# A change to a kernel

A Trainium2 kernel in raw Bass. Each change is traced through the code before it is run; then its result is given, and at the end why.

## The inputs

From the reference program:

~~~python
kernel_name = 'mk_xattn_ffn_d1_seqx_r4_3efd0d'
~~~

The reference program's inputs, by name, type and shape:

~~~text
x: float32 [8, 256, 256]
ctx_1024: float32 [8, 120, 256]
L0_xattn_Wq: float32 [256, 1024]
L0_xattn_bq: float32 [1024]
L0_xattn_Wk: float32 [256, 1024]
L0_xattn_bk: float32 [1024]
L0_xattn_Wv: float32 [256, 1024]
L0_xattn_bv: float32 [1024]
L0_xattn_Wo: float32 [1024, 256]
L0_xattn_bo: float32 [256]
L0_ffn_clip_x: float32 [1]
L0_ffn_clip_down: float32 [1]
L0_ffn_w_gate: float32 [704, 256]
L0_ffn_w_up: float32 [704, 256]
L0_ffn_w_down: float32 [256, 704]
~~~

## The kernel

This version passes the check below. Parts that the changes do not touch are left out, as marked.

~~~python
from contextlib import ExitStack
import concourse.bass as bass
from concourse import mybir
P = 128
B, SQ, DM = 8, 256, 256
SK = 120
H, D = 16, 64
I = 704
KT = DM // P
PAIRS = B // 2
SLOTS = H // 2
QT = SQ // P
TP = 2 * QT
PT = TP * P
NT = B * QT
IT = (I + P - 1) // P
ILAST = I - (IT - 1) * P
CH = NT // TP
WSCALE = 8.0
SOFTMAX_SCALE = D ** -0.5 / (WSCALE * WSCALE)
MASKED = -1.0e30
QMAX = 127.0
ROUND = 1.5 * 2.0 ** 23
EPS = 1e-5
WCHUNKS = 4
WC = H * D // WCHUNKS
OUT_LAG = 5
HALF = SLOTS // 2
def build(nc, x, ctx_in, Wq, bq, Wk, bk, Wv, bv, Wo, bo, clip_x, clip_down, w_gate, w_up, w_down, out):
    f32, f16, bf16 = mybir.dt.float32, mybir.dt.float16, mybir.dt.bfloat16
    ALU, ACT, X = mybir.AluOpType, mybir.ActivationFunctionType, mybir.AxisListType.X
    ds = bass.ds
    with ExitStack() as stack:
        def sem(name):
            return stack.enter_context(nc.semaphore(name))
        def sb(name, shape, dt, scope=stack):
            return scope.enter_context(nc.sbuf_tensor(name, shape, dt))
        x_sb = sb("x_sb", [P, NT, DM], f32)
        ident = sb("ident", [P, P], f32)
# ... lines 40 to 45 left out
        bq_sb = sb("bq_sb", [P, SLOTS], f32)
# ... lines 47 to 74 left out
        W16 = {n: [sb(f"{n}_{part}", [P, KT, H * D], f16, attn) for part in ("hi", "lo")] for n in ("Wq", "Wk", "Wv")}
        Wo_f = sb("Wo_f", [P, SLOTS, DM], f32, attn)
        Wo16 = [sb(f"Wo_{part}", [P, SLOTS, DM], f16, attn) for part in ("hi", "lo")]
        bv_wide = sb("bv_wide", [P, SLOTS, P], f32, attn)
        xh = sb("xh", [P, TP, DM], f32, attn)
        xT = [sb(f"xT_{part}", [P, KT, NT * P], f16, attn) for part in ("hi", "lo")]
# ... lines 81 to 91 left out
        oT = [sb(f"oT_{part}", [P, SLOTS, PT], f16, attn) for part in ("hi", "lo")]
        stage = ExitStack()
        Wstage = {n: sb(f"{n}_stage", [P, KT, H * D], f32, stage) for n in ("Wq", "Wk", "Wv")}
# ... lines 95 to 114 left out
        banks = [stack.enter_context(nc.psum_tensor(f"bank{n}", [P, 512], f32)) for n in range(8)]
# ... lines 116 to 118 left out
        A_bank = banks[6]
        C_bank = banks[7]
# ... lines 121 to 125 left out
        w_scaled, w_hi, wq_lo, wkv_lo, wo_hi, wo_lo = sem("w_scaled"), sem("w_hi"), sem("wq_lo"), sem("wkv_lo"), sem("wo_hi"), sem("wo_lo")
# ... lines 127 to 134 left out
        aux_done, aux_hi, aux_lo = sem("aux_done"), sem("aux_hi"), sem("aux_lo")
        q_done, q_hi, q_lo = sem("q_done"), sem("q_hi"), sem("q_lo")
        kv_done, kv_hi, kv_lo = sem("kv_done"), sem("kv_hi"), sem("kv_lo")
# ... lines 138 to 147 left out
        o_done = [sem("o_done0"), sem("o_done1")]
        ot_done, ot_hi, ot_lo = sem("ot_done"), sem("ot_hi"), sem("ot_lo")
        out_done, out_added = sem("out_done"), sem("out_added")
# ... lines 151 to 159 left out
        block = stack.enter_context(nc.Block())
        def exists(it, j, d):
            return not (is_first(it) and j + d < 0) and not (
                isinstance(it, int) and it == PAIRS - 1 and j + d >= SLOTS)
        def slot_no(it, j, d):
            return it * SLOTS + (j + d)
        def first(it, j, d, n=1):
            return is_first(it) and j + d < n
        def out_tile(it, j):
            n = j - OUT_LAG
            return it * SLOTS + n, n // SLOTS, n % TP, (n % SLOTS) // TP
        def has_out(it, j):
            n = j - OUT_LAG
            return not (isinstance(it, int) and it == 0 and n < 0) and not (
                isinstance(it, int) and it == PAIRS - 1 and n >= SLOTS)
        def has_next_pair(it):
            return not (isinstance(it, int) and it == PAIRS - 1)
        AUX_STEPS = {3: 0, 4: 1, 5: 2}
        WT_STEPS = {2: ("gate", 0), 3: ("gate", 1), 4: ("up", 0), 5: ("up", 1), 6: ("down", 0), 7: ("down", 1)}
        X_bank = banks[2]
        def is_last(it):
            return isinstance(it, int) and it == PAIRS - 1
        def is_first(it):
            return isinstance(it, int) and it == 0
        def finishes(it, j):
            _, off, t, half = out_tile(it, j)
            return (off, t) if has_out(it, j) and half == 1 else None
        def run_steps(eng, step):
            for j in range(-2, SLOTS):
                step(0, j)
            with eng.Fori(1, PAIRS - 1) as it:
                for j in range(SLOTS):
                    step(it, j)
            for j in range(SLOTS + OUT_LAG):
                step(PAIRS - 1, j)
        SECOND_LN = 5
        def is_pair0(pair):
            return isinstance(pair, int) and pair == 0
        def tile_of(tensor, row):
            return tensor[:, ds(row, 1), :].rearrange("p a d -> p (a d)")
        def n_q(it, j):
            return slot_no(it, j, 2) + 1
        def int_view(name):
            if name == "down":
                return w_int[name][:, :].rearrange("p (t n) -> p t n", t=KT)[:, :, 0:I]
            return w_int[name][:, :].rearrange("p (t n) -> p t n", t=IT)
        def xq_bank(g):
            return banks[4 + g % 2][:, :].bitcast(bf16)
        def h_half(g):
            return h[:, g // 2].rearrange("p i t -> p (i t)")[:, (g % 2) * (IT * PT // 2):(g % 2 + 1) * (IT * PT // 2)]
        @block.sync
        def _(sp):
# ... lines 212 to 229 left out
            with nc.sync.Fori(1, PAIRS) as pair:
                sp.wait_ge(aux_done, pair * 3)
                sp.dma_start(ctx_sb[:, :, :], ctx_v[:, ds(pair * 2, 2), :]).then_inc(ctx_in_s, 16)
            out_v = out.rearrange("b (t p) d -> p (b t) d", p=P)
            for t in range(NT // 2):
# ... lines 235 to 238 left out
        def _(pool):
            count = [0]
            def link(ins):
                count[0] += 1
                ins.then_inc(pool_chain, 1)
                pool.wait_ge(pool_chain, count[0])
# ... lines 245 to 256 left out
            def first_rstd(tiles, nth):
                pool.wait_ge(stats_done, nth)
                link(nc.gpsimd.tensor_scalar(xveps[:, tiles], xmv[:, tiles, 1], EPS, None, ALU.add))
                nc.gpsimd.tensor_tensor(xrstd[:, tiles], xveps[:, tiles], minus_half[:, tiles], ALU.pow).then_inc(rstd_done, 1)
            def second_rstd(pair):
                pool.wait_ge(mv_done, pair + 1)
                pool.sem_inc(pool_waited, 1)
                nc.gpsimd.tensor_scalar(veps[:, :], mv[:, :, 1], EPS, None, ALU.add).then_inc(veps_done, 1)
                pool.wait_ge(veps_done, pair + 1)
                nc.gpsimd.tensor_tensor(rstd[:, :], veps[:, :], minus_half[:, 0:TP], ALU.pow).then_inc(pool_rstd, 1)
            def add_bias(pair):
                pool.wait_ge(bo_done, 1)
                pool.wait_ge(ln_done, pair + 1)
                xs = x_sb[:, ds(pair * TP, TP), :]
                nc.gpsimd.tensor_tensor(xs, xs, bo_all[:, :].unsqueeze(1).broadcast_to((P, TP, DM)),
                                        ALU.add).then_inc(xb_done, 1)
            def weights_low(c):
                cols = slice(c * WC, (c + 1) * WC)
                for i, n in ((1, "Wk"), (2, "Wv")):
                    pool.wait_ge(w_hi, 3 * c + i + 1)
                    nc.gpsimd.tensor_tensor(W16[n][1][:, :, cols], Wstage[n][:, :, cols], W16[n][0][:, :, cols],
                                            ALU.subtract).then_inc(wkv_lo, 1)
            first_rstd(slice(0, TP), 1)
            weights_low(0)
            def step(it, j):
                if exists(it, j, 1):
                    n, ring = slot_no(it, j, 1), (j + 1) % 2
                    if first(it, j, 1):
                        pool.wait_ge(consts_done, 5)
                    for hd in range(2):
                        pool.wait_ge(exp_done[hd], n + 1)
                        if not first(it, j, 1, 2):
                            pool.wait_ge(t_done[hd], n - 1)
                        nc.gpsimd.tensor_tensor(prob16[:, ring, hd, 0], prob[:, ring, hd],
                                                ones[:, 0:SK].unsqueeze(1).broadcast_to((P, 4, SK)),
                                                ALU.mult).then_inc(split_hi[hd], 1)
                        pool.wait_ge(split_hi[hd], n + 1)
                        nc.gpsimd.tensor_tensor(prob16[:, ring, hd, 1], prob[:, ring, hd], prob16[:, ring, hd, 0],
                                                ALU.subtract).then_inc(split_lo[hd], 1)
                if is_first(it) and j == -1:
                    first_rstd(slice(TP, NT), 2)
                if is_first(it) and j in (-2, 0, 2):
                    weights_low(j // 2 + 2)
                if is_first(it) and j == 3:
                    add_bias(0)
                if has_next_pair(it) and j == 4:
                    add_bias(it + 1)
                if not is_first(it) and j == SECOND_LN:
                    second_rstd(it - 1)
                if is_last(it) and j in (0, 1, 2):
                    pool.wait_ge(wscale_done, 1)
                    w, at, tiles, width = ((wg_f, 0, IT, DM), (wu_f, IT, IT, DM), (wd_f, 2 * IT, KT, I))[j]
                    for i in range(tiles):
                        last = nc.gpsimd.tensor_scalar(w[:, i, 0:width], w[:, i, 0:width], wrecip[:, at + i:at + i + 1],
                                                       ROUND, ALU.mult, ALU.add)
                    last.then_inc(wround_done, 1)
# ... lines 313 to 323 left out
        def _(act):
            act.wait_ge(bias_in, 16 * 6)
            nc.scalar.activation(clip_exp[:, :], clips[:, :], ACT.Exp, scale=-1.0).then_inc(clip_exp_done, 1)
            def aux(n, what, pair, bank=X_bank):
                act.wait_ge(aux_done, n + 1)
                if what < 2:
                    nc.scalar.activation(xT[0][:, what, ds(pair * PT, PT)], bank[:, :], ACT.Copy).then_inc(aux_hi, 1)
                else:
                    nc.scalar.activation(cT[0][:, :, :], bank[:, 0:KT * 2 * SK].rearrange("p (t n) -> p t n", t=KT),
                                         ACT.Copy).then_inc(aux_hi, 1)
            def weights_hi(c):
                act.wait_ge(w_in[c], 48)
                cols = slice(c * WC, (c + 1) * WC)
                nc.scalar.activation(W16["Wq"][0][:, :, cols], Wstage["Wq"][:, :, cols], ACT.Copy,
                                     scale=WSCALE).then_inc(w_hi, 1)
                for i, n in ((1, "Wk"), (2, "Wv")):
                    nc.scalar.activation(Wstage[n][:, :, cols], Wstage[n][:, :, cols], ACT.Copy, scale=WSCALE).then_inc(w_scaled, 1)
                for i, n in ((1, "Wk"), (2, "Wv")):
                    act.wait_ge(w_scaled, 2 * c + i)
                    nc.scalar.activation(W16[n][0][:, :, cols], Wstage[n][:, :, cols], ACT.Copy).then_inc(w_hi, 1)
            for what in range(3):
                aux(what, what, 0, banks[2 + what])
            weights_hi(0)
            act.wait_ge(wo_in, 16)
            nc.scalar.activation(Wo16[0][:, :, :], Wo_f[:, :, :], ACT.Copy, scale=WSCALE).then_inc(wo_hi, 1)
            def exps(it, j, hd):
                n, ring = slot_no(it, j, 1), (j + 1) % 2
                act.wait_ge(bias_done[hd], n + 1)
                if not first(it, j, 1, 2):
                    act.wait_ge(split_lo[hd], n - 1)
                for u in range(4):
                    last = nc.scalar.activation(prob[:, ring, hd, u], S_bank[hd][:, u * SK:(u + 1) * SK], ACT.Exp,
                                                bias=exp_bias[:, ring, hd, u:u + 1], scale=SOFTMAX_SCALE)
                last.then_inc(exp_done[hd], 1)
            def step(it, j):
                if exists(it, j, -1):
                    m = slot_no(it, j, -1)
                    act.wait_ge(ot_done, m + 1)
                    nc.scalar.activation(oT[0][:, (j - 1) % SLOTS, :], A_bank[:, :], ACT.Copy).then_inc(ot_hi, 1)
                if has_next_pair(it) and (j - 1) in AUX_STEPS:
                    aux((it + 1) * 3 + AUX_STEPS[j - 1], AUX_STEPS[j - 1], it + 1)
                if exists(it, j, 2):
                    n, ring, slot = slot_no(it, j, 2), j % 2, (j + 2) % SLOTS
                    act.wait_ge(kv_done, n + 1)
                    if first(it, j, 2):
                        act.wait_ge(bias_scaled, 1)
                        act.wait_ge(consts_done, 5)
                    nc.scalar.activation(k[0][:, ring, :], C_bank[:, 0:2 * SK], ACT.Identity, bias=bk_sb[:, slot:slot + 1])
                    nc.scalar.activation(v[0][:, (slot // 2) % 2, slot % 2, :, 0:D],
                                         C_bank[0:SK, 2 * SK:2 * SK + WC].rearrange("p (a d) -> p a d", d=D),
                                         ACT.Copy).then_inc(kv_hi, 1)
                if exists(it, j, 1):
                    exps(it, j, 0)
                if exists(it, j, 0):
                    act.wait_ge(t_done[1], slot_no(it, j, 0) + 1)
                    nc.scalar.activation(probT[:, 1], T_bank[1][0:SK, :].rearrange("p (a u c) -> p a u c", a=2, u=4),
                                         ACT.Copy).then_inc(pT_done[1], 1)
                if exists(it, j, 2):
                    act.wait_ge(q_done, n_q(it, j))
                    nc.scalar.activation(q[0][:, j % 2, :], A_bank[:, :], ACT.Identity,
                                         bias=bq_sb[:, (j + 2) % SLOTS:(j + 2) % SLOTS + 1]).then_inc(q_hi, 1)
                if exists(it, j, 1):
                    exps(it, j, 1)
                if is_first(it) and j in (-2, 0, 2):
                    weights_hi(j // 2 + 2)
                if is_first(it) and j == -1:
                    act.wait_ge(bo_psum, 1)
                    nc.scalar.activation(bo_all[:, :], PV_bank[1][:, 0:DM], ACT.Copy).then_inc(bo_done, 1)
            run_steps(nc.scalar, step)
            act.wait_ge(scale_done, 1)
            for g in range(CH):
                xs = xh2[:, g * TP:(g + 1) * TP, :]
                nc.scalar.activation(xs, xs, ACT.Copy, bias=ROUND, scale=scales[:, 1:2]).then_inc(xr_done, 1)
            act.wait_ge(gscale_done, 1)
            for n in range(CH * IT):
                act.wait_ge(gate_done, n + 1)
                if n >= 2:
                    act.wait_ge(h_done, n - 1)
                nc.scalar.activation(sil[:, n % 2, :], banks[n % 2][:, :], ACT.Silu,
                                     scale=gscale[:, n % IT:n % IT + 1]).then_inc(sil_done, 1)
            act.wait_ge(scale_done, 2)
            for g in range(2 * CH):
                nc.scalar.activation(h_half(g), h_half(g), ACT.Copy, bias=ROUND, scale=scales[:, 3:4]).then_inc(hr_done, 1)
        @block.vector
        def _(dve):
            count = [0]
            def link(ins):
                count[0] += 1
                ins.then_inc(dve_chain, 1)
                dve.wait_ge(dve_chain, count[0])
            def first_stats(t0, t1):
                for t in range(t0, t1):
                    last = nc.vector.bn_stats(xstats[:, t], x_sb[:, t, :])
                link(last)
                for t in range(t0, t1):
                    last = nc.vector.bn_aggr(xmv[:, t], xstats[:, t])
                last.then_inc(stats_done, 1)
            def normalise(pair):
                if is_pair0(pair):
                    dve.wait_ge(rstd_done, 1)
                else:
                    dve.wait_ge(rstd_done, 2)
                    dve.wait_ge(aux_done, 3 * pair)
                for t in range(TP):
                    row = pair * TP + t
                    last = nc.vector.tensor_scalar(xh[:, t, :], tile_of(x_sb, row), tile_of(xmv, row)[:, 0:1],
                                                   xrstd[:, ds(row, 1)], ALU.subtract, ALU.mult)
                last.then_inc(ln_done, 1)
            def aux(n, what, pair, bank=X_bank):
                dve.wait_ge(aux_hi, n + 1)
                if what < 2:
                    nc.vector.tensor_tensor(xT[1][:, what, ds(pair * PT, PT)], bank[:, :],
                                            xT[0][:, what, ds(pair * PT, PT)], ALU.subtract).then_inc(aux_lo, 1)
                else:
                    nc.vector.tensor_tensor(cT[1][:, :, :], bank[:, 0:KT * 2 * SK].rearrange("p (t n) -> p t n", t=KT),
                                            cT[0][:, :, :], ALU.subtract).then_inc(aux_lo, 1)
            def wq_low(c):
                dve.wait_ge(w_hi, 3 * c + 1)
                cols = slice(c * WC, (c + 1) * WC)
                nc.vector.scalar_tensor_tensor(out=W16["Wq"][1][:, :, cols], in0=Wstage["Wq"][:, :, cols], scalar=WSCALE,
                                               in1=W16["Wq"][0][:, :, cols], op0=ALU.mult, op1=ALU.subtract).then_inc(wq_lo, 1)
            dve.wait_ge(x_in[0], 16)
            first_stats(0, TP)
# ... lines 447 to 450 left out
            dve.wait_ge(ident_done, 2)
            nc.vector.tensor_copy(ident16[:, :], ident[:, :]).then_inc(consts_done, 1)
            nc.vector.tensor_copy(identb[:, :], ident[:, :]).then_inc(consts_done, 1)
            for what in range(3):
                aux(what, what, 0, banks[2 + what])
# ... lines 456 to 463 left out
            last.then_inc(bv_wide_done, 1)
            def row_maxima(it, j, hd):
                n, ring = slot_no(it, j, 1), (j + 1) % 2
                dve.wait_ge(s_done[hd], n + 1)
                nc.vector.tensor_reduce(row_max[:, ring, hd], S_bank[hd][:, 0:4 * SK].rearrange("p (u k) -> p u k", u=4),
                                        X, ALU.max).then_inc(max_done[hd], 1)
                dve.wait_ge(max_done[hd], n + 1)
                nc.vector.tensor_scalar(exp_bias[:, ring, hd], row_max[:, ring, hd], -SOFTMAX_SCALE, None,
                                        ALU.mult).then_inc(bias_done[hd], 1)
            def divide(it, j, hd):
                n = slot_no(it, j, 0)
                pv = PV_bank[hd][:, 0:4 * (D + 1)].rearrange("p (u c) -> p u c", u=4)
                dve.wait_ge(pv_done[hd], n + 1)
                nc.vector.reciprocal(rden[:, hd], pv[:, :, D]).then_inc(rden_done[hd], 1)
                dve.wait_ge(rden_done[hd], n + 1)
                nc.vector.tensor_tensor(o[:, :, hd, :], pv[:, :, 0:D], rden[:, hd].unsqueeze(2).broadcast_to((P, 4, D)),
                                        ALU.mult).then_inc(o_done[hd], 1)
            def add_out(it, j):
                n, off, t, half = out_tile(it, j)
                dve.wait_ge(out_done, n + 1)
                if half == 0:
                    dve.wait_ge(xb_done, it + off + 1)
                else:
                    dve.wait_ge(out_added, n - TP + 1)
                row = tile_of(x_sb, (it + off) * TP + t)
                nc.vector.scalar_tensor_tensor(out=row, in0=C_bank[:, 0:DM], scalar=1.0 / WSCALE, in1=row,
                                               op0=ALU.mult, op1=ALU.add).then_inc(out_added, 1)
            def second_stats(it, off, t):
                dve.wait_ge(out_added, (it + off) * SLOTS + TP + t + 1)
                dve.sem_inc(dve_waited, 1)
                nc.vector.bn_stats(stats[:, t], tile_of(x_sb, (it + off) * TP + t)).then_inc(bn2_done, 1)
                if t == TP - 1:
                    dve.wait_ge(bn2_done, (it + off + 1) * TP)
                    dve.sem_inc(dve_waited, 1)
                    for i in range(TP):
                        last = nc.vector.bn_aggr(mv[:, i], stats[:, i])
                    last.then_inc(mv_done, 1)
            def second_normalise(pair):
                dve.wait_ge(pool_rstd, pair + 1)
                for t in range(TP):
                    row = pair * TP + t
                    last = nc.vector.tensor_scalar(tile_of(xh2, row), tile_of(x_sb, row), mv[:, t, 0:1], rstd[:, t:t + 1],
                                                   ALU.subtract, ALU.mult)
                last.then_inc(xh2_done, 1)
            def second_peak(pair):
                dve.wait_ge(xh2_done, pair + 1)
                nc.vector.tensor_reduce(xpeak[:, ds(pair, 1)], xh2[:, ds(pair * TP, TP), :].rearrange("p t d -> p (t d)"), X,
                                        ALU.max, apply_absolute_value=True).then_inc(xpeak_done, 1)
            def weight_work(it, j):
                if is_first(it) and j == 3:
                    dve.wait_ge(ffn_w_in, 16 * 5)
                    nc.vector.memset(wg_f[ILAST:P, IT - 1, :], 1.0).then_inc(pad_done, 1)
                    nc.vector.memset(wu_f[ILAST:P, IT - 1, :], 1.0).then_inc(pad_done, 1)
                    nc.vector.memset(wdT[ILAST:P, IT - 1, :], 0.0).then_inc(pad_done, 1)
                    dve.wait_ge(pad_done, 3)
                if is_first(it) and j in (3, 4, 5):
                    at, w = ((0, wg_f[:, :, :]), (IT, wu_f[:, :, :]), (2 * IT, wd_f[:, :, 0:I]))[j - 3]
                    tiles = KT if j == 5 else IT
                    nc.vector.tensor_reduce(wscale[:, at:at + tiles], w, X, ALU.max, apply_absolute_value=True).then_inc(wmax_done, 1)
                if is_first(it) and j == 6:
                    dve.wait_ge(wmax_done, 3)
                    link(nc.vector.tensor_scalar(wscale[:, :], wscale[:, :], 1.0 / QMAX, None, ALU.mult))
                    nc.vector.reciprocal(wrecip[:, :], wscale[:, :]).then_inc(wscale_done, 1)
                    for i in range(KT):
                        last = nc.vector.tensor_scalar(diag[:, i, :], ident[:, :], wscale[:, 2 * IT + i:2 * IT + i + 1], None, ALU.mult)
                    last.then_inc(diag_done, 1)
                    dve.wait_ge(clip_exp_done, 1)
                    link(nc.vector.tensor_scalar(clip_scale[:, :], clip_exp[:, :], 1.0, None, ALU.add))
                    link(nc.vector.reciprocal(clip_scale[:, :], clip_scale[:, :]))
                    link(nc.vector.tensor_scalar(clip_scale[:, :], clip_scale[:, :], 1.0 / QMAX, None, ALU.mult))
                if is_last(it) and j in (1, 2, 3):
                    dve.wait_ge(wround_done, j)
                    name, w = (("gate", wg_f[:, :, :]), ("up", wu_f[:, :, :]), ("down", wd_f[:, :, 0:I]))[j - 1]
                    nc.vector.tensor_scalar(int_view(name), w, ROUND, None, ALU.subtract).then_inc(wint_done, 1)
            def transposed_weight(it, j):
                if is_last(it) and (j - 1) in WT_STEPS:
                    name, kt = WT_STEPS[j - 1]
                    dve.wait_ge(wT_psum, j - min(WT_STEPS))
                    bank = X_bank[:, :].bitcast(bf16)
                    if name == "down":
                        nc.vector.tensor_copy(wdT[:, 0:IT - 1, kt * P:(kt + 1) * P],
                                              bank[:, 0:(IT - 1) * P].rearrange("p (i c) -> p i c", c=P))
                        nc.vector.tensor_copy(wdT[0:ILAST, IT - 1, kt * P:(kt + 1) * P],
                                              bank[0:ILAST, (IT - 1) * P:IT * P]).then_inc(wT_done, 1)
                    else:
                        dst = wgT if name == "gate" else wuT
                        nc.vector.memset(dst[:, kt, I:IT * P], 0.0)
                        nc.vector.tensor_copy(dst[:, kt, 0:I], bank[:, 0:I]).then_inc(wT_done, 1)
                if is_last(it) and j == max(WT_STEPS) + 2:
                    dve.wait_ge(wds_psum, 1)
                    nc.vector.tensor_copy(wd_scale_all[:, :], X_bank[:, 0:DM]).then_inc(wds_done, 1)
            def step(it, j):
                if exists(it, j, -1):
                    m = slot_no(it, j, -1)
                    dve.wait_ge(ot_hi, m + 1)
                    nc.vector.tensor_tensor(oT[1][:, (j - 1) % SLOTS, :], A_bank[:, :], oT[0][:, (j - 1) % SLOTS, :],
                                            ALU.subtract).then_inc(ot_lo, 1)
                if has_next_pair(it) and (j - 1) in AUX_STEPS:
                    aux((it + 1) * 3 + AUX_STEPS[j - 1], AUX_STEPS[j - 1], it + 1)
                transposed_weight(it, j)
                if exists(it, j, 2):
                    n, ring, slot = slot_no(it, j, 2), j % 2, (j + 2) % SLOTS
                    dve.wait_ge(kv_hi, n + 1)
                    nc.vector.scalar_tensor_tensor(out=k[1][:, ring, :], in0=C_bank[:, 0:2 * SK], scalar=bk_sb[:, slot:slot + 1],
                                                   in1=k[0][:, ring, :], op0=ALU.add, op1=ALU.subtract)
                    nc.vector.tensor_tensor(v[1][:, (slot // 2) % 2, slot % 2, :, 0:D],
                                            C_bank[0:SK, 2 * SK:2 * SK + WC].rearrange("p (a d) -> p a d", d=D),
                                            v[0][:, (slot // 2) % 2, slot % 2, :, 0:D], ALU.subtract).then_inc(kv_lo, 1)
                if exists(it, j, 1):
                    row_maxima(it, j, 0)
                    row_maxima(it, j, 1)
                if exists(it, j, 0):
                    dve.wait_ge(t_done[0], slot_no(it, j, 0) + 1)
                    nc.vector.tensor_copy(probT[:, 0], T_bank[0][0:SK, :].rearrange("p (a u c) -> p a u c", a=2, u=4))\
                        .then_inc(pT_done[0], 1)
                weight_work(it, j)
                if exists(it, j, 0) and not first(it, j, 0, 0):
                    divide(it, j, 0)
                if exists(it, j, 2):
                    dve.wait_ge(q_hi, n_q(it, j))
                    nc.vector.scalar_tensor_tensor(out=q[1][:, j % 2, :], in0=A_bank[:, :],
                                                   scalar=bq_sb[:, (j + 2) % SLOTS:(j + 2) % SLOTS + 1],
                                                   in1=q[0][:, j % 2, :], op0=ALU.add, op1=ALU.subtract).then_inc(q_lo, 1)
                if exists(it, j, 0):
                    divide(it, j, 1)
                if has_out(it, j):
                    add_out(it, j)
                if is_first(it) and j in (-2, 0, 2):
                    wq_low(j // 2 + 2)
                if is_first(it) and j == -2:
                    dve.wait_ge(wo_hi, 1)
                    nc.vector.scalar_tensor_tensor(out=Wo16[1][:, :, :], in0=Wo_f[:, :, :], scalar=WSCALE, in1=Wo16[0][:, :, :],
                                                   op0=ALU.mult, op1=ALU.subtract).then_inc(wo_lo, 1)
                    for p in range(1, PAIRS):
                        dve.wait_ge(x_in[p], 16)
                    first_stats(TP, NT)
                if has_next_pair(it) and j == 1:
                    normalise(it + 1)
                if finishes(it, j):
                    second_stats(it, *finishes(it, j))
                if not is_first(it) and j == SECOND_LN + 1:
                    second_normalise(it - 1)
                if not is_first(it) and j == SECOND_LN + 2:
                    second_peak(it - 1)
            run_steps(nc.vector, step)
            second_normalise(PAIRS - 1)
            second_peak(PAIRS - 1)
            dve.wait_ge(xpeak_done, PAIRS)
            nc.vector.tensor_reduce(peak[:, 0:1], xpeak[:, :], X, ALU.max).then_inc(peak_done, 1)
            def spread_scale(which):
                dve.wait_ge(peak_psum, which + 1)
                link(nc.vector.tensor_reduce(peak_row[:, 2 * which + 1:2 * which + 2], banks[7][0:1, 0:P], X, ALU.max))
                link(nc.vector.tensor_scalar(peak_row[:, 2 * which:2 * which + 1], peak_row[:, 2 * which + 1:2 * which + 2],
                                             clip_scale[:, which:which + 1], None, ALU.mult))
                nc.vector.reciprocal(peak_row[:, 2 * which + 1:2 * which + 2], peak_row[:, 2 * which:2 * which + 1])\
                    .then_inc(prow_done, 1)
                dve.wait_ge(scale_psum, which + 1)
                nc.vector.tensor_copy(scales[:, 2 * which:2 * which + 2], banks[7][:, 0:2]).then_inc(scale_done, 1)
# ... lines 622 to 624 left out
            for g in range(CH + 1):
                if g < CH:
                    dve.wait_ge(xc_done, g + 1)
                    nc.vector.tensor_scalar(xq[:, g * TP:(g + 1) * TP, :], xh2[:, g * TP:(g + 1) * TP, :], ROUND, None,
                                            ALU.subtract).then_inc(xq_done, 1)
                if g:
                    dve.wait_ge(xqT_psum, g)
                    nc.vector.tensor_copy(xqT[:, :, (g - 1) * PT:g * PT],
                                          xq_bank(g - 1).rearrange("p (t n) -> p t n", t=KT)).then_inc(xqT_done, 1)
            def smallest(n):
                dve.wait_ge(h_done, n + 1)
                nc.vector.tensor_reduce(lows[:, n:n + 1], h[:, n // IT, n % IT, :], X, ALU.min,
                                        negate=True).then_inc(low_done, 1)
# ... lines 638 to 652 left out
            def output(n):
                dve.wait_ge(down_done, n + 1)
                ys = y[:, 2 * n:2 * n + 2, :]
                nc.vector.scalar_tensor_tensor(out=ys, in0=banks[n % 4][:, :].rearrange("p (t d) -> p t d", t=2),
                                               scalar=scales[:, 2:3], in1=wd_scale_all[:, :].unsqueeze(1).broadcast_to((P, 2, DM)),
                                               op0=ALU.mult, op1=ALU.mult).then_inc(y_done, 1)
                dve.wait_ge(y_done, n + 1)
                nc.vector.tensor_tensor(ys, ys, x_sb[:, 2 * n:2 * n + 2, :], ALU.add).then_inc(res_done, 1)
            for g in range(2 * CH):
                dve.wait_ge(hc_done, g + 1)
                nc.vector.tensor_scalar(hq[:, g // 2].rearrange("p i t -> p (i t)")[:, (g % 2) * (IT * PT // 2):(g % 2 + 1) * (IT * PT // 2)],
                                        h_half(g), ROUND, None, ALU.subtract).then_inc(hq_done, 1)
                if g % 2 == 0 and g >= 2:
                    output(g - 2)
# ... lines 667 to 670 left out
        def _(pe):
            def three(out_ap, lhs, rhs, start, stop):
                passes = ((0, 0), (0, 1), (1, 0))
                for n, (a, b) in enumerate(passes):
                    last = nc.tensor.matmul(out_ap, lhs(a), rhs(b), start=start and n == 0, stop=stop and n == 2)
                return last
            def aux(n, what, pair, bank=X_bank):
                if what < 2:
                    pe.wait_ge(ln_done, pair + 1)
                    for t in range(TP):
                        last = nc.tensor.transpose(bank[:, t * P:(t + 1) * P], xh[:, t, what * P:(what + 1) * P], ident[:, :])
                else:
                    pe.wait_ge(ctx_in_s, (pair + 1) * 16)
                    for kt in range(KT):
                        for b in range(2):
                            at = (kt * 2 + b) * SK
                            last = nc.tensor.transpose(bank[:, at:at + SK], ctx_sb[:, b, kt * P:(kt + 1) * P],
                                                       ident[0:SK, 0:SK])
                last.then_inc(aux_done, 1)
            pe.wait_ge(ident_done, 2)
            for what in range(3):
                aux(what, what, 0, banks[2 + what])
            pe.wait_ge(bias_in, 16 * 6)
            nc.tensor.transpose(S_bank[1][:, 0:3 * SLOTS], bias_rows[:, :], ident[0:3 * SLOTS, 0:3 * SLOTS]).then_inc(bias_cols, 1)
            pe.wait_ge(aux_lo, 3)
            def step(it, j):
                if exists(it, j, -1):
                    m = slot_no(it, j, -1)
                    for hd in range(2):
                        pe.wait_ge(o_done[hd], m + 1)
                    pe.wait_ge(q_lo, slot_no(it, j, 1) + 1 if exists(it, j, 1) else PAIRS * SLOTS)
                    for t in range(TP):
                        b, qt = t // QT, t % QT
                        last = nc.tensor.transpose(A_bank[:, t * P:(t + 1) * P],
                                                   o[:, qt * 2 + b].rearrange("p h d -> p (h d)"), ident[:, :])
                    last.then_inc(ot_done, 1)
                if exists(it, j, 2):
                    n, slot, off = slot_no(it, j, 2), (j + 2) % SLOTS, (j + 2) // SLOTS
                    cols = slice(slot * P, (slot + 1) * P)
                    if is_first(it):
                        pe.wait_ge(wkv_lo, 2 * (slot // 2) + 2 if off == 0 else 2 * WCHUNKS)
                    if has_out(it, j - 1):
                        pe.wait_ge(out_added, out_tile(it, j - 1)[0] + 1)
                    elif not first(it, j, 2):
                        pe.wait_ge(kv_lo, n)
                    if off:
                        pe.wait_ge(aux_lo, (it + 2) * 3)
                    for kt in range(KT):
                        three(C_bank[:, 0:2 * SK], lambda a: W16["Wk"][a][:, kt, cols],
                              lambda a: cT[a][:, kt, :], kt == 0, kt == KT - 1)
                    b, vcols = slot % 2, slice((slot // 2) * WC, (slot // 2 + 1) * WC)
                    for kt in range(KT):
                        last = three(C_bank[0:SK, 2 * SK:2 * SK + WC], lambda a: cT[a][:, kt, b * SK:(b + 1) * SK],
                                     lambda a: W16["Wv"][a][:, kt, vcols], kt == 0, kt == KT - 1)
                    last.then_inc(kv_done, 1)
                if exists(it, j, 1):
                    n, ring = slot_no(it, j, 1), (j + 1) % 2
                    pe.wait_ge(q_lo, n + 1)
                    pe.wait_ge(kv_lo, n + 1)
                    if first(it, j, 1):
                        pe.wait_ge(consts_done, 5)
                    for hd in range(2):
# ... lines 733 to 743 left out
                        last.then_inc(s_done[hd], 1)
                if exists(it, j, 0):
                    n, ring = slot_no(it, j, 0), j % 2
                    for hd in range(2):
                        pe.wait_ge(split_lo[hd], n + 1)
                        if not first(it, j, 0):
                            pe.wait_ge(pT_done[hd], n)
                        if hd == 0 and has_next_pair(it) and (j - 1) in AUX_STEPS:
                            pe.wait_ge(aux_lo, (it + 1) * 3 + AUX_STEPS[j - 1] + 1)
                        if hd == 0 and is_last(it) and (j - 1) in WT_STEPS:
                            pe.wait_ge(wT_done, j - min(WT_STEPS))
                        for part in range(2):
                            for u in range(4):
                                at = (part * 4 + u) * P
                                last = nc.tensor.transpose(T_bank[hd][0:SK, at:at + P], prob16[:, ring, hd, part, u], ident16[:, :])
                        last.then_inc(t_done[hd], 1)
                if exists(it, j, 2):
                    n, slot, off = slot_no(it, j, 2), (j + 2) % SLOTS, (j + 2) // SLOTS
                    cols = slice(slot * P, (slot + 1) * P)
                    if is_first(it):
                        pe.wait_ge(wq_lo, slot // 2 + 1 if off == 0 else WCHUNKS)
                    if exists(it, j, -1):
                        pe.wait_ge(ot_lo, slot_no(it, j, -1) + 1)
                    elif not first(it, j, 2):
                        pe.wait_ge(q_lo, n)
                    for kt in range(KT):
                        last = three(A_bank[:, :], lambda a: W16["Wq"][a][:, kt, cols],
                                     lambda a: xT[a][:, kt, ds((it + off) * PT, PT)], kt == 0, kt == KT - 1)
                    last.then_inc(q_done, 1)
                if exists(it, j, 0):
                    n = slot_no(it, j, 0)
                    if first(it, j, 0):
                        pe.wait_ge(bo_done, 1)
                    if exists(it, j, 1):
                        pe.wait_ge(kv_lo, slot_no(it, j, 1) + 1)
                    for hd in range(2):
                        pe.wait_ge(pT_done[hd], n + 1)
                        if not first(it, j, 0):
                            pe.wait_ge(o_done[hd], n)
                        for u in range(4):
                            b, head = u % 2, 2 * (j % 2) + hd
                            at = u * (D + 1)
                            last = three(PV_bank[hd][:, at:at + D + 1], lambda a: probT[:, hd, a, u],
                                         lambda a: v[a][:, (j // 2) % 2, b, head, :], True, True)
                        last.then_inc(pv_done[hd], 1)
                if has_out(it, j):
                    n, _, t, half = out_tile(it, j)
                    pe.wait_ge(ot_lo, slot_no(it, j, -2) + 1 if exists(it, j, -2) else PAIRS * SLOTS)
                    if is_first(it) and j == OUT_LAG:
                        pe.wait_ge(wo_lo, 1)
                    if exists(it, j, 2):
                        pe.wait_ge(kv_lo, slot_no(it, j, 2) + 1)
                    else:
                        pe.wait_ge(out_added, n)
                    for i in range(HALF):
                        slot = half * HALF + i
                        last = three(C_bank[:, 0:DM], lambda a: oT[a][:, slot, t * P:(t + 1) * P],
                                     lambda a: Wo16[a][:, slot, :], i == 0, i == HALF - 1)
                    last.then_inc(out_done, 1)
                if is_first(it) and j == -2:
                    pe.wait_ge(bv_wide_done, 1)
                    pe.wait_ge(wo_in, 16)
                    for s in range(SLOTS):
                        nc.tensor.matmul(PV_bank[1][:, 0:DM], bv_wide[:, s, :], Wo_f[:, s, :], start=s == 0, stop=False)
                    nc.tensor.matmul(PV_bank[1][:, 0:DM], ones[0:1, :], bo_row[:, :], start=False, stop=True).then_inc(bo_psum, 1)
                if has_next_pair(it) and j in AUX_STEPS:
                    pe.wait_ge(pT_done[0], slot_no(it, j, 0) + 1)
                    aux((it + 1) * 3 + AUX_STEPS[j], AUX_STEPS[j], it + 1)
                if is_last(it) and j in WT_STEPS:
                    name, kt = WT_STEPS[j]
                    pe.wait_ge(wint_done, ("gate", "up", "down").index(name) + 1)
                    pe.wait_ge(pT_done[0], slot_no(it, j, 0) + 1)
                    bank = X_bank[:, :].bitcast(bf16)
                    for i in range(IT):
# ... lines 818 to 827 left out
            def spread_scale(which):
                pe.wait_ge(peak_done, which + 1)
                nc.tensor.transpose(banks[7][0:1, 0:P], peak[:, which:which + 1], ident[:, :]).then_inc(peak_psum, 1)
                pe.wait_ge(prow_done, which + 1)
                nc.tensor.matmul(banks[7][:, 0:2], ones[0:1, :], peak_row[:, 2 * which:2 * which + 2],
                                 start=True, stop=True).then_inc(scale_psum, 1)
# ... lines 834 to 866 left out
_INS = ['x', 'ctx_1024', 'L0_xattn_Wq', 'L0_xattn_bq', 'L0_xattn_Wk', 'L0_xattn_bk', 'L0_xattn_Wv', 'L0_xattn_bv',
        'L0_xattn_Wo', 'L0_xattn_bo', 'L0_ffn_clip_x', 'L0_ffn_clip_down', 'L0_ffn_w_gate', 'L0_ffn_w_up', 'L0_ffn_w_down']
def kernel(**inputs):
# ... lines 870 to 875 left out
    for name in _INS:
        a = np.ascontiguousarray(inputs[name])
        arrays[f"in_{name}"] = a
        args.append(nc.dram_tensor(f"in_{name}", a.shape, mb.dt.from_np(a.dtype), kind="ExternalInput").ap())
    out = nc.dram_tensor("out", (B, SQ, DM), mb.dt.float32, kind="ExternalOutput").ap()
# ... lines 881 to 884 left out
~~~

## The check

Each version is built for the chip and then run in the instruction-level simulator with its race detector on. The run must end, and the outputs must be finite and agree with the reference within bounds. A version can fail by a data race, a semaphore race, a deadlock, NaN or inf, wrong values, a read of memory that it has not written, or a refusal by the build. The simulator fills memory that was never written with NaN and refuses most reads of bytes that still belong to an earlier tile.

## Change 1, to the kernel above

~~~diff
--- before.py
+++ after.py
@@ -174,7 +174,7 @@
                 isinstance(it, int) and it == PAIRS - 1 and n >= SLOTS)
         def has_next_pair(it):
             return not (isinstance(it, int) and it == PAIRS - 1)
-        AUX_STEPS = {3: 0, 4: 1, 5: 2}
+        AUX_STEPS = {2: 0, 3: 1, 4: 2}
         WT_STEPS = {2: ("gate", 0), 3: ("gate", 1), 4: ("up", 0), 5: ("up", 1), 6: ("down", 0), 7: ("down", 1)}
         X_bank = banks[2]
         def is_last(it):
@@ -356,12 +356,6 @@
                                                 bias=exp_bias[:, ring, hd, u:u + 1], scale=SOFTMAX_SCALE)
                 last.then_inc(exp_done[hd], 1)
             def step(it, j):
-                if exists(it, j, -1):
-                    m = slot_no(it, j, -1)
-                    act.wait_ge(ot_done, m + 1)
-                    nc.scalar.activation(oT[0][:, (j - 1) % SLOTS, :], A_bank[:, :], ACT.Copy).then_inc(ot_hi, 1)
-                if has_next_pair(it) and (j - 1) in AUX_STEPS:
-                    aux((it + 1) * 3 + AUX_STEPS[j - 1], AUX_STEPS[j - 1], it + 1)
                 if exists(it, j, 2):
                     n, ring, slot = slot_no(it, j, 2), j % 2, (j + 2) % SLOTS
                     act.wait_ge(kv_done, n + 1)
@@ -372,18 +366,24 @@
                     nc.scalar.activation(v[0][:, (slot // 2) % 2, slot % 2, :, 0:D],
                                          C_bank[0:SK, 2 * SK:2 * SK + WC].rearrange("p (a d) -> p a d", d=D),
                                          ACT.Copy).then_inc(kv_hi, 1)
+                if has_next_pair(it) and (j - 1) in AUX_STEPS:
+                    aux((it + 1) * 3 + AUX_STEPS[j - 1], AUX_STEPS[j - 1], it + 1)
                 if exists(it, j, 1):
                     exps(it, j, 0)
                 if exists(it, j, 0):
                     act.wait_ge(t_done[1], slot_no(it, j, 0) + 1)
                     nc.scalar.activation(probT[:, 1], T_bank[1][0:SK, :].rearrange("p (a u c) -> p a u c", a=2, u=4),
                                          ACT.Copy).then_inc(pT_done[1], 1)
+                if exists(it, j, -1):
+                    m = slot_no(it, j, -1)
+                    act.wait_ge(ot_done, m + 1)
+                    nc.scalar.activation(oT[0][:, (j - 1) % SLOTS, :], A_bank[:, :], ACT.Copy).then_inc(ot_hi, 1)
+                if exists(it, j, 1):
+                    exps(it, j, 1)
                 if exists(it, j, 2):
                     act.wait_ge(q_done, n_q(it, j))
                     nc.scalar.activation(q[0][:, j % 2, :], A_bank[:, :], ACT.Identity,
                                          bias=bq_sb[:, (j + 2) % SLOTS:(j + 2) % SLOTS + 1]).then_inc(q_hi, 1)
-                if exists(it, j, 1):
-                    exps(it, j, 1)
                 if is_first(it) and j in (-2, 0, 2):
                     weights_hi(j // 2 + 2)
                 if is_first(it) and j == -1:
@@ -553,14 +553,9 @@
                     dve.wait_ge(wds_psum, 1)
                     nc.vector.tensor_copy(wd_scale_all[:, :], X_bank[:, 0:DM]).then_inc(wds_done, 1)
             def step(it, j):
-                if exists(it, j, -1):
-                    m = slot_no(it, j, -1)
-                    dve.wait_ge(ot_hi, m + 1)
-                    nc.vector.tensor_tensor(oT[1][:, (j - 1) % SLOTS, :], A_bank[:, :], oT[0][:, (j - 1) % SLOTS, :],
-                                            ALU.subtract).then_inc(ot_lo, 1)
-                if has_next_pair(it) and (j - 1) in AUX_STEPS:
-                    aux((it + 1) * 3 + AUX_STEPS[j - 1], AUX_STEPS[j - 1], it + 1)
                 transposed_weight(it, j)
+                if exists(it, j, 1):
+                    row_maxima(it, j, 0)
                 if exists(it, j, 2):
                     n, ring, slot = slot_no(it, j, 2), j % 2, (j + 2) % SLOTS
                     dve.wait_ge(kv_hi, n + 1)
@@ -569,25 +564,25 @@
                     nc.vector.tensor_tensor(v[1][:, (slot // 2) % 2, slot % 2, :, 0:D],
                                             C_bank[0:SK, 2 * SK:2 * SK + WC].rearrange("p (a d) -> p a d", d=D),
                                             v[0][:, (slot // 2) % 2, slot % 2, :, 0:D], ALU.subtract).then_inc(kv_lo, 1)
+                if has_next_pair(it) and (j - 1) in AUX_STEPS:
+                    aux((it + 1) * 3 + AUX_STEPS[j - 1], AUX_STEPS[j - 1], it + 1)
                 if exists(it, j, 1):
-                    row_maxima(it, j, 0)
                     row_maxima(it, j, 1)
                 if exists(it, j, 0):
                     dve.wait_ge(t_done[0], slot_no(it, j, 0) + 1)
                     nc.vector.tensor_copy(probT[:, 0], T_bank[0][0:SK, :].rearrange("p (a u c) -> p a u c", a=2, u=4))\
                         .then_inc(pT_done[0], 1)
-                weight_work(it, j)
-                if exists(it, j, 0) and not first(it, j, 0, 0):
-                    divide(it, j, 0)
-                if exists(it, j, 2):
-                    dve.wait_ge(q_hi, n_q(it, j))
-                    nc.vector.scalar_tensor_tensor(out=q[1][:, j % 2, :], in0=A_bank[:, :],
-                                                   scalar=bq_sb[:, (j + 2) % SLOTS:(j + 2) % SLOTS + 1],
-                                                   in1=q[0][:, j % 2, :], op0=ALU.add, op1=ALU.subtract).then_inc(q_lo, 1)
-                if exists(it, j, 0):
-                    divide(it, j, 1)
+                if exists(it, j, -1):
+                    m = slot_no(it, j, -1)
+                    dve.wait_ge(ot_hi, m + 1)
+                    nc.vector.tensor_tensor(oT[1][:, (j - 1) % SLOTS, :], A_bank[:, :], oT[0][:, (j - 1) % SLOTS, :],
+                                            ALU.subtract).then_inc(ot_lo, 1)
                 if has_out(it, j):
                     add_out(it, j)
+                if exists(it, j, 0):
+                    divide(it, j, 0)
+                    divide(it, j, 1)
+                weight_work(it, j)
                 if is_first(it) and j in (-2, 0, 2):
                     wq_low(j // 2 + 2)
                 if is_first(it) and j == -2:
@@ -605,6 +600,11 @@
                     second_normalise(it - 1)
                 if not is_first(it) and j == SECOND_LN + 2:
                     second_peak(it - 1)
+                if exists(it, j, 2):
+                    dve.wait_ge(q_hi, n_q(it, j))
+                    nc.vector.scalar_tensor_tensor(out=q[1][:, j % 2, :], in0=A_bank[:, :],
+                                                   scalar=bq_sb[:, (j + 2) % SLOTS:(j + 2) % SLOTS + 1],
+                                                   in1=q[0][:, j % 2, :], op0=ALU.add, op1=ALU.subtract).then_inc(q_lo, 1)
             run_steps(nc.vector, step)
             second_normalise(PAIRS - 1)
             second_peak(PAIRS - 1)
@@ -694,16 +694,6 @@
             nc.tensor.transpose(S_bank[1][:, 0:3 * SLOTS], bias_rows[:, :], ident[0:3 * SLOTS, 0:3 * SLOTS]).then_inc(bias_cols, 1)
             pe.wait_ge(aux_lo, 3)
             def step(it, j):
-                if exists(it, j, -1):
-                    m = slot_no(it, j, -1)
-                    for hd in range(2):
-                        pe.wait_ge(o_done[hd], m + 1)
-                    pe.wait_ge(q_lo, slot_no(it, j, 1) + 1 if exists(it, j, 1) else PAIRS * SLOTS)
-                    for t in range(TP):
-                        b, qt = t // QT, t % QT
-                        last = nc.tensor.transpose(A_bank[:, t * P:(t + 1) * P],
-                                                   o[:, qt * 2 + b].rearrange("p h d -> p (h d)"), ident[:, :])
-                    last.then_inc(ot_done, 1)
                 if exists(it, j, 2):
                     n, slot, off = slot_no(it, j, 2), (j + 2) % SLOTS, (j + 2) // SLOTS
                     cols = slice(slot * P, (slot + 1) * P)
@@ -757,19 +747,30 @@
                                 at = (part * 4 + u) * P
                                 last = nc.tensor.transpose(T_bank[hd][0:SK, at:at + P], prob16[:, ring, hd, part, u], ident16[:, :])
                         last.then_inc(t_done[hd], 1)
-                if exists(it, j, 2):
-                    n, slot, off = slot_no(it, j, 2), (j + 2) % SLOTS, (j + 2) // SLOTS
-                    cols = slice(slot * P, (slot + 1) * P)
-                    if is_first(it):
-                        pe.wait_ge(wq_lo, slot // 2 + 1 if off == 0 else WCHUNKS)
-                    if exists(it, j, -1):
-                        pe.wait_ge(ot_lo, slot_no(it, j, -1) + 1)
-                    elif not first(it, j, 2):
-                        pe.wait_ge(q_lo, n)
-                    for kt in range(KT):
-                        last = three(A_bank[:, :], lambda a: W16["Wq"][a][:, kt, cols],
-                                     lambda a: xT[a][:, kt, ds((it + off) * PT, PT)], kt == 0, kt == KT - 1)
-                    last.then_inc(q_done, 1)
+                if exists(it, j, -1):
+                    m = slot_no(it, j, -1)
+                    for hd in range(2):
+                        pe.wait_ge(o_done[hd], m + 1)
+                    pe.wait_ge(q_lo, slot_no(it, j, 1) + 1 if exists(it, j, 1) else PAIRS * SLOTS)
+                    for t in range(TP):
+                        b, qt = t // QT, t % QT
+                        last = nc.tensor.transpose(A_bank[:, t * P:(t + 1) * P],
+                                                   o[:, qt * 2 + b].rearrange("p h d -> p (h d)"), ident[:, :])
+                    last.then_inc(ot_done, 1)
+                if has_out(it, j):
+                    n, _, t, half = out_tile(it, j)
+                    pe.wait_ge(ot_lo, slot_no(it, j, -2) + 1 if exists(it, j, -2) else PAIRS * SLOTS)
+                    if is_first(it) and j == OUT_LAG:
+                        pe.wait_ge(wo_lo, 1)
+                    if exists(it, j, 2):
+                        pe.wait_ge(kv_lo, slot_no(it, j, 2) + 1)
+                    else:
+                        pe.wait_ge(out_added, n)
+                    for i in range(HALF):
+                        slot = half * HALF + i
+                        last = three(C_bank[:, 0:DM], lambda a: oT[a][:, slot, t * P:(t + 1) * P],
+                                     lambda a: Wo16[a][:, slot, :], i == 0, i == HALF - 1)
+                    last.then_inc(out_done, 1)
                 if exists(it, j, 0):
                     n = slot_no(it, j, 0)
                     if first(it, j, 0):
@@ -786,20 +787,19 @@
                             last = three(PV_bank[hd][:, at:at + D + 1], lambda a: probT[:, hd, a, u],
                                          lambda a: v[a][:, (j // 2) % 2, b, head, :], True, True)
                         last.then_inc(pv_done[hd], 1)
-                if has_out(it, j):
-                    n, _, t, half = out_tile(it, j)
-                    pe.wait_ge(ot_lo, slot_no(it, j, -2) + 1 if exists(it, j, -2) else PAIRS * SLOTS)
-                    if is_first(it) and j == OUT_LAG:
-                        pe.wait_ge(wo_lo, 1)
-                    if exists(it, j, 2):
-                        pe.wait_ge(kv_lo, slot_no(it, j, 2) + 1)
-                    else:
-                        pe.wait_ge(out_added, n)
-                    for i in range(HALF):
-                        slot = half * HALF + i
-                        last = three(C_bank[:, 0:DM], lambda a: oT[a][:, slot, t * P:(t + 1) * P],
-                                     lambda a: Wo16[a][:, slot, :], i == 0, i == HALF - 1)
-                    last.then_inc(out_done, 1)
+                if exists(it, j, 2):
+                    n, slot, off = slot_no(it, j, 2), (j + 2) % SLOTS, (j + 2) // SLOTS
+                    cols = slice(slot * P, (slot + 1) * P)
+                    if is_first(it):
+                        pe.wait_ge(wq_lo, slot // 2 + 1 if off == 0 else WCHUNKS)
+                    if exists(it, j, -1):
+                        pe.wait_ge(ot_lo, slot_no(it, j, -1) + 1)
+                    elif not first(it, j, 2):
+                        pe.wait_ge(q_lo, n)
+                    for kt in range(KT):
+                        last = three(A_bank[:, :], lambda a: W16["Wq"][a][:, kt, cols],
+                                     lambda a: xT[a][:, kt, ds((it + off) * PT, PT)], kt == 0, kt == KT - 1)
+                    last.then_inc(q_done, 1)
                 if is_first(it) and j == -2:
                     pe.wait_ge(bv_wide_done, 1)
                     pe.wait_ge(wo_in, 16)
~~~

### Trace

1. Hunks in order.
   - `AUX_STEPS` moves from 3, 4, 5 to 2, 3, 4 (X_bank, xT, cT, aux_*).
   - Scalar `step` becomes kv, aux, exps 0, probT[1], oT hi, exps 1, q hi.
   - Vector `step` becomes transposed_weight, row_maxima 0, kv low, aux, row_maxima 1, probT[0], oT low, add_out, both divides, weight_work. Its q low goes last.
   - Tensor `step` becomes kv(j+2), scores(j+1), T(j), ot(j-1), out(j-5), PV(j), q(j+2). Every moved block keeps its waits.

2. Does the earlier aux overwrite `cT` while it is in use? Tensor aux 2 runs at j=4, so Scalar and Vector write `cT` at j=5. There Tensor kv still reads it for slot 7. Scalar first passes `act.wait_ge(kv_done, n + 1)` for slot 7 and only then writes cT[0]. Vector writes cT[1] after `aux_hi`. At j=6 kv needs `aux_lo` >= (it+2)*3, for it=0 that is 6. Both sides are ordered.

3. Aux inputs: `normalise(it+1)` runs at j=1, and Tensor aux at j=2 waits `ln_done` >= pair+1. `normalise` waits `aux_done` >= 3*pair, which the previous aux set supplies. The xT slices differ by pair. The ctx load waits on counts and only has to be ready one step earlier.

4. X_bank: aux waits `pT_done[0]` of slot j. The next T head 0 waits `aux_lo` (it+1)*3+AUX_STEPS[j-1]+1. Vector reaches aux after row_maxima 0 and kv low; scores precede T on Tensor, so no cycle forms.

5. A_bank: ot(j-1) waits `q_lo` for slot j+1, done by Vector at the end of step j-1. q(j+2) then waits `ot_lo` of slot j-1. At it=0, j=0 no ot exists, so `q_lo` >= 2 guards it. At j=1, ot needs `q_lo` >= 3, which step 0 gives. In the last pair j=7 needs 32, reached at step 5. Scalar and Vector reads of the bank are chained by ot_hi and q_hi.

6. C_bank: kv waits `out_added` of step j-1's tile, or `kv_lo` n before outputs begin. Out waits `kv_lo` of slot j+2, then add_out waits `out_done`. In the tail it waits `out_added` n. One accumulation follows another, with readers closed between them.

7. Is `o`, a single buffer, overwritten early? divide(j) waits `pv_done`, and PV(j) stands behind ot(j-1) on Tensor. The Trainium skill's TensorE page says matmuls start and complete in program order, so the transposes have finished. PV(j) waits `o_done` n before reusing its banks.

8. `oT`: tile 0 at j=5 reads slots 0..3 with `ot_lo` >= 4. Slot 0 is rewritten at global step 9, after ot there, while tile 3 was read at step 8. Slot 4 is rewritten at step 13, after tile 7 at step 12. At step 9 the output reads slots 4..7 while slot 0 is written: disjoint.

9. Rings. k and q for slot j+2 overwrite slot j, whose scores ran at step j-1, before kv_done or q_done. v at even j overwrites the chunk of PV(j-1), which precedes kv(j+2). probT is rewritten after T(j), itself after PV(j-1). PV's second batch waits `kv_lo` for slot j+1. The hidden score lines include S_bank's reuse wait; it cannot be judged, but exps 1 now precedes q hi, so no exp moved behind a later score.

10. Cycle inside a middle step: kv → kv_hi; scores → row_maxima 0 → kv_lo; T → probT; ot → ot_hi → ot_lo; out → add_out; PV → divide; q → q_hi → q_lo. Each engine lists them compatibly. Scalar's ot_hi precedes exps 1, yet ot needs only split_lo of slot j, produced in step j-1.

11. First trips: at j=-2 Vector runs `wq_low(1)`, needing w_hi 4, before q low. Scalar issues weights_hi(1) after q_hi, without waiting for q_lo, and Tensor q needs only wq_lo 1. At j=0 slot 2 needs wq_lo 2, available; j=2 and j=4 need 3 and 4, supplied at steps 0 and 2. The bo product follows q at -2 and PV at 0 waits `bo_done`. No circle.

12. Late work: `wint_done` 1, 2, 3 come at last-pair j=1, 2, 3, before gate, up and down transposes at 2, 4, 6. add_out(j) precedes second_stats, whose own `out_added` wait remains. Pool's rstd at 5 comes after mv_done at 4; second_normalise at 6 waits `pool_rstd`. Operands and engines are unchanged, as are sizes.

13. Parts of kernel and step are left out; the printed lines show no unordered access. The riskiest new access is the `cT` write at j=5, closed by the Scalar `kv_done` wait placed before aux. The forecast is a pass.

Verdict before the run: it passes the check (chance of passing: 89 in 100).

### Result

The version passed the check.

## Why change 1 passed

A near version failed with a data race:

~~~text
RaceCondition: Single-core race (core 0)
WRITE(cT_hi) without proper synchronization with prior op READ(cT_hi) which is PE instruction #535, but this WRITE is only synchronized with PE instructions through #532.
Prior Instruction I-3173 :  PE Matmult out=[dt.float32@bank7_set:[[512, 128], [1, 240]]] in=[dt.float16@cT_hi_set:[[480, 128], [1, 240]], dt.float16@Wk_lo_set+896:[[2048, 128], [1, 128]]] start_tensor_calc=False stop_tensor_calc=False tile_size=(128, 128) tile_position=(0, 0) 
[cut]
~~~

From that version to this one:

~~~diff
--- before.py
+++ after.py
@@ -357,6 +357,4 @@
                 last.then_inc(exp_done[hd], 1)
             def step(it, j):
-                if has_next_pair(it) and (j - 1) in AUX_STEPS:
-                    aux((it + 1) * 3 + AUX_STEPS[j - 1], AUX_STEPS[j - 1], it + 1)
                 if exists(it, j, 2):
                     n, ring, slot = slot_no(it, j, 2), j % 2, (j + 2) % SLOTS
@@ -369,4 +367,6 @@
                                          C_bank[0:SK, 2 * SK:2 * SK + WC].rearrange("p (a d) -> p a d", d=D),
                                          ACT.Copy).then_inc(kv_hi, 1)
+                if has_next_pair(it) and (j - 1) in AUX_STEPS:
+                    aux((it + 1) * 3 + AUX_STEPS[j - 1], AUX_STEPS[j - 1], it + 1)
                 if exists(it, j, 1):
                     exps(it, j, 0)
@@ -554,6 +554,4 @@
                     nc.vector.tensor_copy(wd_scale_all[:, :], X_bank[:, 0:DM]).then_inc(wds_done, 1)
             def step(it, j):
-                if has_next_pair(it) and (j - 1) in AUX_STEPS:
-                    aux((it + 1) * 3 + AUX_STEPS[j - 1], AUX_STEPS[j - 1], it + 1)
                 transposed_weight(it, j)
                 if exists(it, j, 1):
@@ -567,4 +565,6 @@
                                             C_bank[0:SK, 2 * SK:2 * SK + WC].rearrange("p (a d) -> p a d", d=D),
                                             v[0][:, (slot // 2) % 2, slot % 2, :, 0:D], ALU.subtract).then_inc(kv_lo, 1)
+                if has_next_pair(it) and (j - 1) in AUX_STEPS:
+                    aux((it + 1) * 3 + AUX_STEPS[j - 1], AUX_STEPS[j - 1], it + 1)
                 if exists(it, j, 1):
                     row_maxima(it, j, 1)
~~~

With `AUX_STEPS = {2: 0, 3: 1, 4: 2}`, Tensor transposes the next pair's context at j=4, so Scalar overwrites `cT[0]` at j=5. That is also the step in which Tensor's kv block reads `cT` for slot 7, the last slot of the current pair. The `aux_done` wait inside `aux` orders the transposes of step 4, not this step's kv matmuls.

The line that closes it is Scalar's `act.wait_ge(kv_done, n + 1)`, now met before `aux`. `kv_done` is incremented by the last matmul of slot 7. Vector's write of `cT[1]` waits for `aux_hi`, so it inherits that order.

The near version ran Scalar's `aux` ahead of that wait. Its message names a WRITE of `cT_hi` ordered only through PE #532 against a READ by PE #535, a matmul into `bank7` with `Wk_lo_set+896`. 896 = 7 × 128, which is slot 7. The message names the read; that the write is Scalar's `aux` copy at j=5 follows from the code.

In the passing kernel before the change, the context copy ran at j=6, after Scalar had already met slot 7's `kv_done` wait at j=5. The rule, that a write must be ordered after an earlier read of the same bytes, comes from the check and the message.

On a chip. No chip run of this version is shown, and a pass in the simulator leaves that open.

The trace in hindsight. The forecast was right. Step 2 decided it: it placed the `cT` write at j=5 beside slot 7's kv and found the Scalar wait on `kv_done`, the very order that the near version lacked.

Step 10 is false in "ot needs only split_lo of slot j". The ot block itself waits on `o_done[hd]` at m+1 and on `q_lo`. It also stands behind the scores and T(j) on Tensor, with their waits on `q_lo`, `kv_lo`, `pT_done` and, after an aux step, `aux_lo`. The printed ones do not depend on this step's exps 1, so the conclusion holds.

Step 9 left the reuse wait of `S_bank` open because its lines are left out. The pass settles that doubt, and the absence of a deadlock, for the simulator only.

To carry over. When a software-pipelined refill of a single buffer is moved one step earlier, find the last read of the old contents and check that the writing engine has met that read's completion wait, or a wait that inherits that order, before the write, not merely later in the same step.
